# A change to a kernel

A Trainium2 kernel in Tile for eight cores. Each change is traced through the code before it is run; then its result is given, and at the end why.

## The inputs

From the reference program:

~~~python
kernel_name = 'mk_recurrent_d1_jaxref_r2_12dc44'
~~~

The reference program's inputs, by name, type and shape, before any split over the cores:

~~~text
L0_attn_x: bfloat16 [4, 1024, 1024]
L0_attn_qkv_w: bfloat16 [3072, 1024]
L0_attn_qkv_norm_w: bfloat16 [1024]
L0_attn_proj_w: bfloat16 [1024, 1024]
L0_attn_proj_norm_w: bfloat16 [1024]
L0_attn_norm_w: bfloat16 [1024]
L0_attn_s: bfloat16 [16]
L0_ffn_weight: bfloat16 [1024, 1024]
L0_ffn_bias: bfloat16 [1024]
~~~

## The kernel

This version passes the check below.

~~~python
import concourse.bass as bass
from concourse import mybir
from concourse.libnrt import (
    PhysicalAddress,
    get_dma_mask_from_physical,
    logical_to_physical_core_id,
)
from concourse.kernels.custom_comms.operand import DstId, remote_transfer
from concourse.masks import make_identity
F32 = mybir.dt.float32
BF = mybir.dt.bfloat16
U16 = mybir.dt.uint16
ALU = mybir.AluOpType
AF = mybir.ActivationFunctionType
AX = mybir.AxisListType
ET = mybir.EngineType
EPS32 = 1.1920928955078125e-07
NSTEP = 8
def input_shard_spec():
    hg = ("core_b", "hbm")
    return {
        "L0_attn_x": ("core_a", None, None),
        "L0_attn_proj_w": (hg, None),
        "L0_attn_norm_w": (hg,),
        "L0_attn_proj_norm_w": (hg,),
        "L0_attn_s": (hg,),
        "L0_ffn_weight": (hg, None),
        "L0_ffn_bias": (hg,),
    }
def _peers(arm):
    first = arm.logical - arm.logical % 8
    phys = [
        logical_to_physical_core_id(first + r, arm.node_id_4, trn_type="TRN2")
        for r in range(8)
    ]
    return arm.logical % 8, phys
def _split(me, dsts, total):
    per, taken, out = total // len(dsts), 0, {}
    for d in sorted(dsts, key=lambda d: bin(get_dma_mask_from_physical(me, d)).count("1")):
        free = get_dma_mask_from_physical(me, d) & ~taken
        mine = [e for e in range(16) if free >> e & 1][:per]
        assert len(mine) == per
        out[d] = sum(1 << e for e in mine)
        taken |= out[d]
    return [out[d] for d in dsts]
def kernel(tc, ins, outs):
    with tc.manual_schedule():
        _body(tc, ins, outs)
def _body(tc, ins, outs):
    nc = tc.nc
    x = ins["L0_attn_x"]
    qkv_w = ins["L0_attn_qkv_w"]
    proj_w = ins["L0_attn_proj_w"]
    ffn_w = ins["L0_ffn_weight"]
    out = outs[0]
    V, S, G, T = nc.vector, nc.scalar, nc.gpsimd, nc.tensor
    pools = []
    def pool(**kw):
        p = tc.tile_pool(**kw)
        pools.append(p)
        return p.__enter__()
    const = pool(name="const", bufs=1)
    wpool = pool(name="wpool", bufs=1)
    xin = pool(name="xin", bufs=1)
    hpool = pool(name="hpool", bufs=2)
    small = pool(name="small", bufs=4)
    zpool = pool(name="zpool", bufs=4)
    wkeep = pool(name="wkeep", bufs=1)
    wtmp_cm = tc.tile_pool(name="wtmp", bufs=1)
    wtmp = wtmp_cm.__enter__()
    psM = pool(name="psM", bufs=4, space=bass.MemoryType.PSUM)
    psS = pool(name="psS", bufs=2, space=bass.MemoryType.PSUM)
    psO = pool(name="psO", bufs=1, space=bass.MemoryType.PSUM)
    def sb(shape, dt=F32, name=None):
        return const.tile(shape, dt, name=name)
    wh = [[wtmp.tile([128, 1024], BF, name="wh%d_%d" % (j, i)) for i in range(2)] for j in range(3)]
    wn = {j: wkeep.tile([128, 2, 1024], BF, name="wn%d" % j) for j in (3, 4)}
    ffn_v = ffn_w[:, :].rearrange("(a p) d -> p a d", p=128)
    nc.scalar.dma_start(out=wn[3][:, 0, :], in_=ffn_v[:, 0, :])
    s_row = sb([1, 4], BF, "s_row")
    nc.scalar.dma_start(out=s_row[:], in_=ins["L0_attn_s"][:].unsqueeze(0))
    vec = sb([12, 128], BF, "vec")
    bias_bc = sb([128, 256], BF, "bias_bc")
    pid = nc.sync.partition_id()
    hg, bg = pid % 4, pid // 4
    xt = {}
    def load_x(rnd, bb):
        t = xin.tile([128, 1024], BF, name="xt%d" % bb)
        nc.sync.dma_start(out=t[:], in_=x[bb, bass.ds(hg * 128 + rnd * 512, 128), :])
        xt[rnd, bb] = t
    row0, row1 = hg * 256 + bg * 128, hg * 256 - bg * 128 + 128
    def load_qkv(j, i):
        row = row1 + j * 1024 if i else row0 + j * 1024
        nc.sync.dma_start(out=wh[j][i][:], in_=qkv_w[bass.ds(row, 128), :])
    load_x(0, 0)
    nc.sync.dma_start(out=wn[3][:, 1, :], in_=ffn_v[:, 1, :])
    load_x(0, 1)
    for j in range(3):
        load_qkv(j, 0)
    nc.sync.dma_start(out=vec[0:8, :], in_=ins["L0_attn_qkv_norm_w"][:].rearrange("(k p) -> k p", p=128))
    nc.sync.dma_start(out=vec[8:10, :], in_=ins["L0_attn_norm_w"][:].rearrange("(k p) -> k p", p=128))
    nc.sync.dma_start(out=vec[10:12, :], in_=ins["L0_attn_proj_norm_w"][:].rearrange("(k p) -> k p", p=128))
    nc.sync.dma_start(out=bias_bc[:], in_=ins["L0_ffn_bias"][:].partition_broadcast(128))
    bg_v = nc.vector.partition_id() // 4
    bg_s = nc.scalar.partition_id() // 4
    ones = sb([128, 128], F32, "ones")
    V.memset(ones[:], 1.0)
    onesb = sb([128, 128], BF, "onesb")
    V.memset(onesb[:], 1.0)
    mhalf = sb([128, 4], F32, "mhalf")
    V.memset(mhalf[:], -0.5)
    ident = sb([128, 128], BF, "ident")
    make_identity(nc, ident[:])
    iota_t = sb([128, 128], F32, "iota_t")
    G.iota(iota_t[:], pattern=[[1, 128]], base=0, channel_multiplier=0, allow_small_or_imprecise_dtypes=True)
    diff = sb([128, 128], F32, "diff")
    G.iota(diff[:], pattern=[[1, 128]], base=0, channel_multiplier=-1, allow_small_or_imprecise_dtypes=True)
    rev = sb([128, 1], F32, "rev")
    G.iota(rev[:], pattern=[[1, 1]], base=128, channel_multiplier=-1, allow_small_or_imprecise_dtypes=True)
    V.tensor_scalar(out=diff[:], in0=diff[:], scalar1=0.0, scalar2=None, op0=ALU.max)
    QB, VP, SB = [], [], []
    for i in range(2):
        t = sb([128, 2, 2, 2, 128], BF, "QB%d" % i)
        G.memset(t[:], 0.0)
        QB.append(t)
        t = sb([128, 2, 4, 128], BF, "VP%d" % i)
        G.memset(t[:], 0.0)
        VP.append(t)
        t = sb([128, 2, 2, 128], BF, "SB%d" % i)
        G.memset(t[:], 0.0)
        SB.append(t)
    S32 = [sb([128, 2, 2, 64], F32, "S32_%d" % i) for i in range(2)]
    mall = [sb([1, 8, 2], F32, "mall%d" % i) for i in range(3)]
    hT = [[wpool.tile([128, 1028], BF, name="hT%d_%d" % (c, bb)) for bb in range(2)] for c in range(NSTEP)]
    LAST = NSTEP - 1
    yall = [sb([128, 4, 520], BF, "yall%d" % c) for c in range(LAST)]
    yl = [sb([128, 4, 264], BF, "yl%d" % bb) for bb in range(2)]
    dpool = pool(name="dpool", bufs=1, space=bass.MemoryType.DRAM)
    obuf = [dpool.tile([4, 128, 1024], BF, name="obuf%d" % c) for c in range(LAST)]
    ol = [sb([128, 8, 256], BF, "ol%d" % bb) for bb in range(2)]
    groups = [list(range(8))]
    nsem = [3, 4, NSTEP + 1, NSTEP + 1, 7]
    col = tc.collective(
        replica_groups=groups, sems=sum(nsem),
        shared_outs=[t[:] for t in mall] + [t[:] for h in hT for t in h] + [t[:] for t in yall + yl + obuf + ol])
    cc = col.__enter__()
    free_sems = list(cc.sems)
    def take(n):
        r = free_sems[:n]
        del free_sems[:n]
        return r
    sem_m = take(3)
    sem_h = [take(2) for rnd in range(2)]
    sem_y = take(NSTEP + 1)
    sem_o = take(NSTEP + 1)
    slots = {"m": take(1), "h": take(2), "y": take(2), "o": take(2)}
    unsettled = {}
    def slot_of(key):
        (kind, i) = key
        ring = slots[kind]
        for k in [k for k in unsettled if k[0] == kind and (k[1] - i) % len(ring) == 0]:
            settle(k)
        return ring[i % len(ring)]
    def sent(key, slot, n, src):
        unsettled[key] = (slot, n, src)
    def settle(key):
        if key in unsettled:
            slot, n, src = unsettled.pop(key)
            cc.wait_inc(slot, n, acquire_for_writing=[src], block_collective=True)
    def mean_send(i, src):
        slot = slot_of(("m", i))
        for arm in tc.SwitchCoreId([ET.Pool], n=256):
            r, phys = _peers(arm)
            tr = []
            for d, m in zip(phys, _split(phys[r], phys, 16)):
                pa = PhysicalAddress.from_phys(d)
                tr.append(remote_transfer(dst_ids=[DstId(rid=pa.rid, pnc=pa.pnc)], dma_engine_mask=m,
                                          remote_sem=sem_m[i].sem, src=src, dst=mall[i][:, r, :]))
            cc.remote_dma_fused(tr, local_sem=slot)
        sent(("m", i), slot, 16, src)
        cc.wait_inc(sem_m[i], 16, acquire=[mall[i][:]])
    def group_send(key, src, dst_of, sem):
        slot = slot_of(key)
        for arm in tc.SwitchCoreId([ET.Pool], n=256):
            r, phys = _peers(arm)
            me, g0 = phys[r], r - r % 4
            dsts = phys[g0:g0 + 4]
            tr = []
            for d, m in zip(dsts, _split(me, dsts, 16)):
                pa = PhysicalAddress.from_phys(d)
                tr.append(remote_transfer(dst_ids=[DstId(rid=pa.rid, pnc=pa.pnc)], dma_engine_mask=m,
                                          remote_sem=sem.sem, src=src, dst=dst_of(r % 4)))
            cc.remote_dma_fused(tr, local_sem=slot)
        sent(key, slot, 16, src)
    def ln_stats(rnd, bb):
        st = small.tile([128, 2, 6], F32, name="st")
        for i in range(2):
            V.bn_stats(out=st[:, i, :], in_=xt[rnd, bb][:, i * 512:(i + 1) * 512])
        mv = small.tile([128, 2], F32, name="mv")
        V.bn_aggr(out=mv[:], in_=st[:])
        return (mv, *ln_tail(mv[:, 1:2], 1.0))
    def ln_tail(var, scale):
        a = small.tile([128, 2], F32, name="xa")
        V.tensor_scalar(out=a[:, 0:1], in0=var, scalar1=(1.0 + EPS32) * scale, scalar2=EPS32 * 1e-5, op0=ALU.mult, op1=ALU.add)
        V.tensor_scalar(out=a[:, 1:2], in0=var, scalar1=scale, scalar2=1e-5, op0=ALU.mult, op1=ALU.add)
        ap = small.tile([128, 2], F32, name="xap")
        G.tensor_tensor(out=ap[:], in0=a[:], in1=mhalf[:, 0:2], op=ALU.pow)
        return a, ap
    def ln_sum_act(rnd, bb):
        xv = xt[rnd, bb]
        mv = small.tile([128, 2], F32, name="mv")
        sums = small.tile([128, 2], F32, name="xsum")
        junk = new_z()
        jv = junk[:, 0:4, :].rearrange("p k f -> p (k f)")
        S.activation(out=jv, in_=xv[:], func=AF.Copy, accum_out=sums[:, 0:1])
        V.tensor_scalar(out=mv[:, 0:1], in0=sums[:, 0:1], scalar1=1.0 / 1024, scalar2=None, op0=ALU.mult)
        V.tensor_scalar(out=mv[:, 1:2], in0=sums[:, 0:1], scalar1=-1.0 / 1024, scalar2=None, op0=ALU.mult)
        S.activation(out=jv, in_=xv[:], func=AF.Square, bias=mv[:, 1:2], accum_out=sums[:, 1:2])
        return mv, sums
    def ln_ratio(stats, hs, part):
        mv, a, ap = stats
        if part == 0:
            ic = small.tile([128, 2], F32, name="xic")
            V.tensor_scalar(out=ic[:, 0:1], in0=ap[:, 1:2], scalar1=a[:, 0:1], scalar2=ap[:, 0:1], op0=ALU.mult, op1=ALU.mult)
            V.memset(hs[:, 1026:1028], 0.0)
            st_ic[0] = ic
        else:
            ic = st_ic[0]
            V.tensor_copy(out=hs[:, 1024:1025], in_=ic[:, 0:1])
            V.tensor_tensor(out=hs[:, 1025:1026], in0=ic[:, 0:1], in1=hs[:, 1024:1025], op=ALU.subtract)
    st_ic = {}
    def ln_apply(rnd, bb, stats, late=False):
        mv, a, ap = stats
        h = hpool.tile([128, 1024], BF, name="h")
        V.tensor_scalar(out=h[:], in0=xt[rnd, bb][:], scalar1=mv[:, 0:1], scalar2=ap[:, 0:1],
                        op0=ALU.subtract, op1=ALU.mult)
        hs = hpool.tile([128, 1028], BF, name="hsend")
        if not late:
            ln_ratio(stats, hs, 0)
            ln_ratio(stats, hs, 1)
        return h, hs
    def h_transpose(h):
        ps = psM.tile([128, 8, 128], BF, name="psT", tag="mm")
        for k in range(8):
            T.transpose(ps[:, k, :], h[:, k * 128:(k + 1) * 128], ident[:])
        return ps
    def send_h(rnd, bb, hs):
        group_send(("h", 2 * rnd + bb), hs[:], lambda g: hT[g + 4 * rnd][bb][:], sem_h[rnd][bb])
        cc.wait_inc(sem_h[rnd][bb], 16, acquire=[hT[g + 4 * rnd][bb][:] for g in range(4)])
    wq = wpool.tile([128, 8, 256], BF, name="wq")
    wkv = wpool.tile([128, 8, 512], BF, name="wkv")
    wf = wpool.tile([128, 8, 256], BF, name="wf")
    wp = wpool.tile([128, 8, 256], BF, name="wp")
    wT = [wq[:], wkv[:, :, 0:256], wkv[:, :, 256:512], wf[:], wp[:]]
    wabs = {}
    def w_and(j):
        t = wkeep.tile([128, 1024], BF, name="wabs", bufs=3)
        src = wh[j][0][:] if j < 3 else wn[j][:, bass.ds(bg_v, 1), :].rearrange("p a d -> p (a d)")
        V.tensor_scalar(out=t[:].bitcast(U16), in0=src.bitcast(U16), scalar1=0x7FFF, scalar2=None, op0=ALU.bitwise_and)
        wabs[j] = t
    def w_sum(j, dst):
        for i in range(8):
            T.matmul(dst, lhsT=wabs[j][:, i * 128:(i + 1) * 128], rhs=onesb[:, 0:1], start=i == 0, stop=i == 7)
    def w_tr(j, a):
        ps = psM.tile([128, 8, 128], BF, name="psT", tag="mm")
        for k in range(8):
            src = wh[j][a] if j < 3 else wn[j][:, a, :]
            T.transpose(ps[:, k, :], src[:, k * 128:(k + 1) * 128], ident[:])
        return ps
    def w_ev(j, a, ps, eng):
        dst = wT[j][:, :, a * 128:(a + 1) * 128]
        if eng is S:
            S.copy(out=dst, in_=ps[:])
        else:
            V.tensor_copy(out=dst, in_=ps[:])
    def z_act(z, w, inv):
        S.activation(out=z, in_=w, func=AF.Copy, scale=inv, bias=192.0)
    def z_dve(z, w, inv):
        V.tensor_scalar(out=z, in0=w, scalar1=inv, scalar2=192.0, op0=ALU.mult, op1=ALU.add)
    def z_low(z):
        V.tensor_scalar(out=z, in0=z, scalar1=-192.0, scalar2=-1.0, op0=ALU.add, op1=ALU.max)
    def z_high(w, z):
        V.tensor_scalar(out=w, in0=z, scalar1=1.0, scalar2=None, op0=ALU.min)
    def z_high_nw(w, z, nw):
        for k in range(8):
            V.tensor_scalar(out=w[:, k, :], in0=z[:, k, :], scalar1=1.0, scalar2=nw[:, k:k + 1], op0=ALU.min, op1=ALU.mult)
    def new_z():
        return zpool.tile([128, 8, 256], BF, name="z")
    def mean_in(i, lo):
        T.matmul(pacc[:, lo:lo + 16], lhsT=ones[0:1, :], rhs=mall[i][:].rearrange("p r f -> p (r f)"), start=True, stop=True)
        tot = sb([128, 2], F32, "tot%d" % i)
        V.tensor_reduce(out=tot[:], in_=pacc[:, lo:lo + 16].rearrange("p (r f) -> p f r", f=2), axis=AX.X, op=ALU.add)
        return tot
    st = {}
    def warm(n):
        for i in range(n):
            T.matmul(cps[:, 1, :, :].rearrange("p b t -> p (b t)"), lhsT=onesb[:], rhs=wf[:, 0, :], start=True, stop=True)
    def htv(c, bb, k):
        return hT[c][bb][:, k * 128:(k + 1) * 128]
    def new_mm():
        return psM.tile([128, 2, 256], F32, name="mm", tag="mm")
    def qk_mm(c, j, ps, bb):
        for p in range(2):
            for k in range(8):
                T.matmul(ps[:, p, bb * 128:(bb + 1) * 128], lhsT=wT[j][:, k, p * 128:(p + 1) * 128],
                         rhs=htv(c, bb, k), start=k == 0, stop=k == 7)
    def q_ev(c, ps):
        qb = QB[c % 2]
        pv = ps[:].rearrange("q p (b t) -> q (p b) t", b=2)
        qv = qb[:].rearrange("q p b h t -> q (p b) h t")
        V.tensor_copy(out=qv[0:64, :, 0, :], in_=pv[0:64])
        S.copy(out=qv[64:128, :, 1, :], in_=pv[64:128])
        ql = work.tile([128, 2, 2, 128], BF, name="ql")
        V.tensor_tensor(out=ql[:], in0=ps[:].rearrange("q p (b t) -> q p b t", b=2),
                        in1=lamq[:].unsqueeze(2).to_broadcast([128, 2, 2, 128]), op=ALU.mult)
        st["ql", c] = ql
    def k_ev(c, ps):
        kt = work.tile([128, 2, 256], BF, name="kt")
        S.copy(out=kt[:], in_=ps[:])
        st["kt", c] = kt
    def tok_mm(c, j, ps, bb):
        for k in range(8):
            T.matmul(ps[:, bb, :], lhsT=htv(c, bb, k), rhs=wT[j][:, k, :], start=k == 0, stop=k == 7)
    def v_ev(c, ps):
        vp = VP[c % 2]
        vv = bass.AP(vp.tensor, vp[:].offset, [vp[:].ap[0], [256, 4], [192, 2], [1, 64]])
        S.copy(out=vv, in_=ps[:].rearrange("q b (p h e) -> q (b p) h e", p=2, h=2))
    def scores(c):
        last = c == NSTEP - 1
        qb, kt = QB[c % 2], st["kt", c]
        sps = []
        for bb in range(2):
            ps = psS.tile([128, 4, 128], F32, name="sc")
            for p in range(2):
                T.matmul(ps[:, 2 * p:2 * p + 2, :], lhsT=kt[:, p, bb * 128:(bb + 1) * 128],
                         rhs=qb[:, p, bb, :, :], start=True, stop=True)
            sps.append(ps)
        if not last:
            kps = psM.tile([128, 8, 128], BF, name="psT", tag="mm")
            for bb in range(2):
                for p in range(2):
                    T.transpose(kps[:, bb * 2 + p, :], kt[:, p, bb * 128:(bb + 1) * 128], ident[:])
        st["pr"] = []
        for bb in range(2):
            pm = work.tile([128, 4, 128], BF, name="pm", bufs=3)
            V.tensor_tensor(out=pm[:], in0=sps[bb][:], in1=mask[:], op=ALU.mult)
            st["pr"].append(pm)
        if not last:
            kr = work.tile([128, 2, 4, 64], BF, name="kr")
            V.tensor_tensor(out=kr[:], in0=kps[:, 0:4, :].rearrange("q (b p) (h d) -> q b (p h) d", b=2, h=2),
                            in1=lamr[:].unsqueeze(1).unsqueeze(3).to_broadcast([128, 2, 4, 64]), op=ALU.mult)
            st["kr"] = kr
    def ops_mm(c):
        pr, vp, ql, sbd = st["pr"], VP[c % 2], st["ql", c], SB[(c + 1) % 2]
        if c < LAST:
            ops = st["ops"] = psO.tile([128, 2, 2, 128], F32, name="ops")
            dst = [[ops[:, p, bb, :] for p in range(2)] for bb in range(2)]
        else:
            for bb in range(2):
                st["ops", bb] = psO.tile([128, 2, 128], F32, name=("ops", "kvps")[bb])
            dst = [[st["ops", bb][:, p, :] for p in range(2)] for bb in range(2)]
        for bb in range(2):
            for p in range(2):
                for h in range(2):
                    T.matmul(dst[bb][p], lhsT=vp[:, bb, 2 * p + h, :], rhs=pr[bb][:, 2 * p + h, :],
                             start=h == 0, stop=(h == 1 and c == 0))
                if c > 0:
                    T.matmul(dst[bb][p], lhsT=sbd[:, bb, p, :], rhs=ql[:, p, bb, :], start=False, stop=True)
    def kv_mm(c):
        vp, kr = VP[c % 2], st["kr"]
        kvp = psO.tile([128, 2, 2, 128], F32, name="kvps")
        for bb in range(2):
            for p in range(2):
                rhs = bass.AP(vp.tensor, vp[:].offset + bb * 512 + p * 256, [vp[:].ap[0], [192, 2], [1, 64]])
                T.matmul(kvp[:, bb, p, :], lhsT=kr[:, bb, 2 * p:2 * p + 2, :].rearrange("q h d -> q (h d)"),
                         rhs=rhs, start=True, stop=True)
        st["kvp"] = kvp
    def y_scale(c):
        ops = st["ops"]
        ysend = work.tile([128, 520], BF, name="ysend", bufs=4)
        sq = work.tile([128, 2, 2, 128], BF, name="sq")
        S.activation(out=sq[:], in_=ops[:], func=AF.Square)
        for p in range(2):
            V.tensor_scalar(out=ysend[:, p * 256:(p + 1) * 256], in0=ops[:, p, :, :].rearrange("q b t -> q (b t)"),
                            scalar1=nwy[:, p:p + 1], scalar2=None, op0=ALU.mult)
        st["ysend"], st["sq"] = ysend, sq
    def y_scale_last(bb):
        ops = st["ops", bb]
        ysend = work.tile([128, 264], BF, name="ysl", bufs=2)
        sq = work.tile([128, 2, 128], BF, name="sql", bufs=2)
        S.activation(out=sq[:], in_=ops[:], func=AF.Square)
        for p in range(2):
            V.tensor_scalar(out=ysend[:, p * 128:(p + 1) * 128], in0=ops[:, p, :],
                            scalar1=nwy[:, p:p + 1], scalar2=None, op0=ALU.mult)
        return ysend, sq
    def stats_last(bb, ysend, sq):
        sps = psS.tile([128, 2], F32, name="sc")
        for p in range(2):
            T.matmul(sps[:], lhsT=sq[:, p, :], rhs=stw[:, p, :], start=p == 0, stop=p == 1)
        V.tensor_copy(out=ysend[:, 256:258], in_=sps[:])
        V.tensor_tensor(out=ysend[:, 258:260], in0=sps[:], in1=ysend[:, 256:258], op=ALU.subtract)
        V.memset(ysend[:, 260:264], 0.0)
        i = LAST + bb
        group_send(("y", i), ysend[:], lambda g: yl[bb][:, g, :], sem_y[i])
        cc.wait_inc(sem_y[i], 16, acquire=[yl[bb][:]])
    def kv_add(c):
        s_new, kvp = S32[c % 2], st["kvp"]
        for hh in range(2):
            sl = slice(64 * hh, 64 * hh + 64)
            kvs = kvp[sl, :, :, 64 * hh:64 * hh + 64]
            if c == 0:
                V.tensor_copy(out=s_new[sl], in_=kvs)
            else:
                V.tensor_tensor(out=s_new[sl], in0=kvs, in1=st["dec"][sl], op=ALU.add)
    def kv_post(c):
        s_new, sb_new = S32[c % 2], SB[c % 2]
        for hh in range(2):
            sl = slice(64 * hh, 64 * hh + 64)
            G.tensor_copy(out=sb_new[sl, :, :, 64 * hh:64 * hh + 64], in_=s_new[sl])
        dec = small.tile([128, 2, 2, 64], F32, name="dec", bufs=2)
        G.tensor_tensor(out=dec[:], in0=s_new[:], in1=lamT[:].unsqueeze(1).unsqueeze(3).to_broadcast([128, 2, 2, 64]),
                        op=ALU.mult)
        st["dec"] = dec
    def stats_mm(c):
        sq = st["sq"]
        sps = psS.tile([128, 2, 2], F32, name="sc")
        for bb in range(2):
            for p in range(2):
                T.matmul(sps[:, bb, :], lhsT=sq[:, p, bb, :], rhs=stw[:, p, :], start=p == 0, stop=p == 1)
        spf = sps[:].rearrange("q b s -> q (b s)")
        ysend = st["ysend"]
        V.tensor_copy(out=ysend[:, 512:516], in_=spf)
        V.tensor_tensor(out=ysend[:, 516:520], in0=spf, in1=ysend[:, 512:516], op=ALU.subtract)
    def send_y(c):
        group_send(("y", c), st["ysend"][:], lambda g: yall[c][:, g, :], sem_y[c])
        cc.wait_inc(sem_y[c], 16, acquire=[yall[c][:]])
    gs = {}
    fs_of = {}
    def ffn_fs(c, eng):
        fs = small.tile([128, 2], F32, name="fs", bufs=6)
        for bb in range(2):
            eng.tensor_tensor(out=fs[:, bb:bb + 1], in0=hT[c][bb][:, 1024:1025], in1=hT[c][bb][:, 1025:1026], op=ALU.add)
        eng.tensor_tensor(out=fs[:], in0=fs[:], in1=meff[:, 1:2].to_broadcast([128, 2]), op=ALU.mult)
        return fs
    def ffn_ev(c, ps):
        fs = fs_of.pop(c) if c in fs_of else ffn_fs(c, V)
        zf = work.tile([128, 2, 256], F32, name="zf")
        for bb in range(2):
            V.scalar_tensor_tensor(out=zf[:, bb, :], in0=ps[:, bb, :], scalar=fs[:, bb:bb + 1], in1=bias_bc[:],
                                   op0=ALU.mult, op1=ALU.add)
        g = work.tile([128, 2, 256], BF, name="g", bufs=6)
        S.activation(out=g[:], in_=zf[:], func=AF.Silu)
        gs[c] = g
    def rr_chain(c, ya, lo, nb, scaled=True):
        ss = small.tile([128, 2 * nb], F32, name="ss%d" % nb)
        V.tensor_reduce(out=ss[:], in_=ya[:, :, lo:lo + 4 * nb].rearrange("q g (l f) -> q f g l", l=2), axis=AX.XY, op=ALU.add)
        sv_ = ss[:].rearrange("q (b s) -> q b s", s=2)
        r1 = small.tile([128, nb], F32, name="r1%d" % nb)
        V.tensor_scalar(out=r1[:], in0=sv_[:, :, 0], scalar1=cst[:, 2:3], scalar2=1e-6 * EPS32, op0=ALU.mult, op1=ALU.add)
        r2 = small.tile([128, nb], F32, name="r2%d" % nb)
        V.scalar_tensor_tensor(out=r2[:], in0=sv_[:, :, 1], scalar=cst[:, 0:1], in1=r1[:], op0=ALU.mult, op1=ALU.add)
        G.tensor_tensor(out=r2[:], in0=r2[:], in1=mhalf[:, 0:nb], op=ALU.pow)
        if not scaled:
            return r2
        rr = small.tile([128, nb], F32, name="rr%d" % nb)
        G.tensor_tensor(out=rr[:], in0=r2[:], in1=cst[:, 1:2].to_broadcast([128, nb]), op=ALU.mult)
        return rr
    def proj_mm(c, bb, ps):
        ya = yall[c]
        for j in range(8):
            o = (j % 2) * 256 + bb * 128
            T.matmul(ps[:, bb, :], lhsT=ya[:, j // 2, o:o + 128], rhs=wT[4][:, j, :], start=j == 0, stop=j == 7)
    def proj_ev(c, ps, rr):
        g = gs[c]
        tmp = work.tile([128, 2, 256], BF, name="tmp")
        for bb in range(2):
            V.scalar_tensor_tensor(out=tmp[:, bb, :], in0=ps[:, bb, :], scalar=rr[:, bb:bb + 1], in1=g[:, bb, :],
                                   op0=ALU.mult, op1=ALU.mult)
        ob = work.tile([128, 2, 256], BF, name="ob", bufs=4)
        V.tensor_tensor(out=ob[:], in0=tmp[:], in1=xs[:, :, c, :], op=ALU.add)
        return ob
    def send_o(c, ob):
        slot = slot_of(("o", c))
        for arm in tc.SwitchCoreId([ET.Pool, ET.SP], n=256):
            r, phys = _peers(arm)
            pa = PhysicalAddress.from_phys(phys[0])
            (m,) = _split(phys[r], [phys[0]], 8)
            g0 = (r % 4) * 256
            cc.remote_dma_fused([remote_transfer(
                dst_ids=[DstId(rid=pa.rid, pnc=pa.pnc)], dma_engine_mask=m, remote_sem=sem_o[c].sem, src=ob[:],
                dst=obuf[c][2 * (r // 4):2 * (r // 4) + 2, :, g0:g0 + 256].rearrange("b p f -> p b f"))], local_sem=slot)
            if r == 0:
                cc.wait_inc(sem_o[c], 64, acquire=[obuf[c][:]])
                nc.sync.dma_start(out=out[:, c * 128:(c + 1) * 128, :], in_=obuf[c][:])
        sent(("o", c), slot, 8, ob[:])
    def out_last(bb, gl):
        c = LAST
        rr = rr_chain(c, yl[bb], 256, 1, False)
        ps = new_mm()
        for j in range(8):
            o = (j % 2) * 128
            T.matmul(ps[:, 0, :], lhsT=yl[bb][:, j // 2, o:o + 128], rhs=wT[4][:, j, :], start=j == 0, stop=j == 7)
        tmp = work.tile([128, 256], BF, name="tmpl")
        V.scalar_tensor_tensor(out=tmp[:], in0=ps[:, 0, :], scalar=rr[:, 0:1], in1=gl[:, bb, :], op0=ALU.mult, op1=ALU.mult)
        ob = work.tile([128, 256], BF, name="obl")
        V.tensor_tensor(out=ob[:], in0=tmp[:], in1=xs[:, bb, c, :], op=ALU.add)
        i = LAST + bb
        slot = slot_of(("o", i))
        for arm in tc.SwitchCoreId([ET.Pool, ET.SP], n=256):
            r, phys = _peers(arm)
            pa = PhysicalAddress.from_phys(phys[0])
            (m,) = _split(phys[r], [phys[0]], 8)
            cc.remote_dma_fused([remote_transfer(
                dst_ids=[DstId(rid=pa.rid, pnc=pa.pnc)], dma_engine_mask=m, remote_sem=sem_o[i].sem, src=ob[:],
                dst=ol[bb][:, r, :])], local_sem=slot)
            if r == 0:
                cc.wait_inc(sem_o[i], 64, acquire=[ol[bb][:]])
                for bg in range(2):
                    nc.sync.dma_start(
                        out=out[2 * bg + bb, c * 128:(c + 1) * 128, :].rearrange("p (h f) -> p h f", h=4),
                        in_=ol[bb][:, 4 * bg:4 * bg + 4, :])
        sent(("o", i), slot, 8, ob[:])
    def proj_scale():
        tot = mean_in(2, 64)
        V.tensor_scalar(out=meff[:, 2:3], in0=tot[:, 0:1], scalar1=1.0 / (1024 * 1024), scalar2=1e-5, op0=ALU.mult, op1=ALU.max)
        V.reciprocal(out=minv[:, 2:3], in_=meff[:, 2:3])
    def proj_tr():
        zp = new_z()
        st["zp"] = zp
        for a in range(2):
            z_act(zp[:, :, a * 128:(a + 1) * 128], w_tr(4, a)[:], minv[:, 2:3])
    def proj_quant():
        zp = st["zp"]
        z_low(zp[:, :, 0:256])
        z_high(wp[:], zp[:, :, 0:256])
        m3 = sb([128, 1], F32, "m3")
        V.tensor_scalar(out=m3[:], in0=meff[:, 0:1], scalar1=meff[:, 0:1], scalar2=meff[:, 0:1], op0=ALU.mult, op1=ALU.mult)
        V.tensor_scalar(out=cst[:, 0:1], in0=m3[:], scalar1=m3[:, 0:1], scalar2=1.0 / (64 * 1024), op0=ALU.mult, op1=ALU.mult)
        V.tensor_scalar(out=cst[:, 1:2], in0=m3[:], scalar1=meff[:, 2:3], scalar2=0.125, op0=ALU.mult, op1=ALU.mult)
        V.tensor_scalar(out=cst[:, 2:3], in0=cst[:, 0:1], scalar1=EPS32, scalar2=None, op0=ALU.mult)
    cps = psO.tile([128, 2, 2, 128], F32, name="ops")
    T.matmul(cps[:, 0, 0, 0:4], lhsT=onesb[0:1, :], rhs=s_row[:], start=True, stop=True)
    s_neg = sb([128, 4], F32, "s_neg")
    V.tensor_scalar(out=s_neg[:], in0=cps[:, 0, 0, 0:4], scalar1=-1.0, scalar2=None, op0=ALU.mult)
    sc_neg = sb([128, 2], F32, "sc_neg")
    sv = s_neg[:].rearrange("p (a b) -> p a b", b=2)
    V.tensor_copy(out=sc_neg[0:64, :], in_=sv[0:64, :, 0])
    V.tensor_copy(out=sc_neg[64:128, :], in_=sv[64:128, :, 1])
    lamq = sb([128, 2, 128], BF, "lamq")
    lamT = sb([128, 2], F32, "lamT")
    mask = sb([128, 4, 128], F32, "mask")
    lamr = sb([128, 4], F32, "lamr")
    pacc = psO.tile([128, 512], F32, name="kvps")
    meff = sb([128, 3], F32, "meff")
    minv = sb([128, 3], F32, "minv")
    msend = [sb([1, 2], F32, "msend%d" % i) for i in range(3)]
    part = sb([128, 8], F32, "part")
    for t in msend:
        V.memset(t[:], 0.0)
    f0 = w_tr(3, 0)
    w_ev(3, 0, f0, S)
    stx = small.tile([128, 2, 6], F32, name="st")
    for i in range(2):
        V.bn_stats(out=stx[:, i, :], in_=xt[0, 0][:, i * 512:(i + 1) * 512])
    w_and(3)
    mvx = small.tile([128, 2], F32, name="mv")
    V.bn_aggr(out=mvx[:], in_=stx[:])
    st00 = (mvx, *ln_tail(mvx[:, 1:2], 1.0))
    f1 = w_tr(3, 1)
    w_ev(3, 1, f1, S)
    w_sum(3, pacc[:, 3:4])
    V.tensor_copy(out=part[:, 3:4], in_=pacc[:, 3:4])
    T.matmul(cps[0:1, 0, 1, 8:9], lhsT=part[:, 3:4], rhs=ones[:, 0:1], start=True, stop=True)
    V.tensor_copy(out=msend[1][:, 0:1], in_=cps[0:1, 0, 1, 8:9])
    mean_send(1, msend[1][:])
    h00, hs00 = ln_apply(0, 0, st00, late=True)
    qa = w_tr(0, 0)
    hp = h_transpose(h00)
    ln_ratio(st00, hs00, 0)
    w_and(0)
    mv1, sum1 = ln_sum_act(0, 1)
    w_and(1)
    ln_ratio(st00, hs00, 1)
    w_and(2)
    V.tensor_copy(out=hs00[:, 0:1024], in_=hp[:].rearrange("p k t -> p (k t)"))
    send_h(0, 0, hs00)
    w_sum(0, pacc[:, 0:1])
    w_sum(1, pacc[:, 1:2])
    w_sum(2, pacc[:, 2:3])
    V.tensor_copy(out=part[:, 0:3], in_=pacc[:, 0:3])
    T.matmul(cps[0:1, 0, 1, 0:3], lhsT=ones[:, 0:1], rhs=part[:, 0:3], start=True, stop=True)
    a1, ap1 = ln_tail(sum1[:, 1:2], 1.0 / 1024)
    V.tensor_reduce(out=msend[0][:, 0:1], in_=cps[0:1, 0, 1, 0:3], axis=AX.X, op=ALU.add)
    mean_send(0, msend[0][:])
    totF = mean_in(1, 32)
    V.tensor_scalar(out=meff[:, 1:2], in0=totF[:, 0:1], scalar1=1.0 / (1024 * 1024), scalar2=None, op0=ALU.mult)
    V.tensor_scalar(out=minv[:, 1:2], in0=meff[:, 1:2], scalar1=1e-10, scalar2=None, op0=ALU.add)
    V.reciprocal(out=minv[:, 1:2], in_=minv[:, 1:2])
    ka = w_tr(1, 0)
    va = w_tr(2, 0)
    h01, hs01 = ln_apply(0, 1, (mv1, a1, ap1), late=True)
    z = new_z()
    zf_ = z[:]
    z_dve(zf_, wf[:], minv[:, 1:2])
    ln_ratio((mv1, a1, ap1), hs01, 0)
    z_low(zf_)
    ln_ratio((mv1, a1, ap1), hs01, 1)
    z_high(wf[:], zf_)
    for h in range(4):
        S.activation(out=mask[:, h, :], in_=diff[:], func=AF.Exp, scale=s_neg[:, h:h + 1])
    warm(2)
    hp = h_transpose(h01)
    S.copy(out=hs01[:, 0:1024], in_=hp[:].rearrange("p k t -> p (k t)"))
    send_h(0, 1, hs01)
    for p in range(2):
        S.activation(out=lamq[:, p, :], in_=iota_t[:], func=AF.Exp, scale=sc_neg[:, p:p + 1])
    S.activation(out=lamT[:], in_=sc_neg[:], func=AF.Exp, scale=128.0)
    S.activation(out=lamr[:], in_=s_neg[:], func=AF.Exp, scale=rev[:, 0:1])
    G.affine_select(out=mask[:], in_=mask[:], pattern=[[0, 4], [1, 128]], compare_op=ALU.is_ge,
                    fill=0.0, base=0, channel_multiplier=-1)
    vps = psS.tile([128, 12], BF, name="sc")
    T.transpose(vps[:], vec[:], ident[0:12, 0:12])
    vcol = sb([128, 12], F32, "vcol")
    V.tensor_copy(out=vcol[:], in_=vps[:])
    nwq32, nwo32 = vcol[:, 0:8], vcol[:, 8:10]
    stw = sb([128, 2, 2], BF, "stw")
    G.memset(stw[:], 1.0)
    G.tensor_tensor(out=stw[:, :, 1], in0=nwo32, in1=nwo32, op=ALU.mult)
    nwy = sb([128, 2], F32, "nwy")
    G.tensor_tensor(out=nwy[:], in0=nwo32, in1=vcol[:, 10:12], op=ALU.mult)
    cst = sb([128, 4], F32, "cst")
    gate = sb([1, 4], BF, "gate")
    nc.sync.dma_start(out=gate[:, 0:2], in_=hs00[0:1, 0:2])
    load_qkv(0, 1)
    load_qkv(1, 1)
    load_qkv(2, 1)
    nc.sync.dma_start(out=gate[:, 2:4], in_=hs01[0:1, 0:2])
    nc.sync.dma_start(out=wn[4][:], in_=proj_w[:, :].rearrange("(a p) d -> p a d", p=128))
    load_x(1, 1)
    load_x(1, 0)
    xs = wpool.tile([128, 2, NSTEP, 256], BF, name="xs")
    for bb in range(2):
        nc.sync.dma_start(out=xs[:, bb, :, :],
                          in_=x[bb].rearrange("(c p) d -> p c d", p=128)[:, :, bass.ds(hg * 256, 256)])
    def z_of(z, j, i, ps, eng):
        bgr = bg_s if eng is S else bg_v
        lo = bgr * -128 + 128 if i else bgr * 128
        dst = z[:, :, bass.ds(lo, 128)]
        if eng is S:
            z_act(dst, ps[:], minv[:, 0:1])
        else:
            z_dve(dst, ps[:], minv[:, 0:1])
    psf = {}
    warm(2)
    totA = mean_in(0, 16)
    V.tensor_scalar(out=meff[:, 0:1], in0=totA[:, 0:1], scalar1=1.0 / (3072 * 1024), scalar2=1e-5, op0=ALU.mult, op1=ALU.max)
    V.reciprocal(out=minv[:, 0:1], in_=meff[:, 0:1])
    zq, zk, zv = new_z(), new_z(), new_z()
    z_of(zq, 0, 0, qa, S)
    warm(2)
    z_of(zk, 1, 0, ka, S)
    qb = w_tr(0, 1)
    z_of(zq, 0, 1, qb, S)
    z_low(zq[:])
    z_high_nw(wq[:], zq[:], nwq32)
    psf[0] = psS.tile([128, 2, 256], F32, name="sc")
    tok_mm(0, 3, psf[0], 0)
    z_of(zv, 2, 0, va, S)
    kb = w_tr(1, 1)
    z_of(zk, 1, 1, kb, S)
    psf[1] = psS.tile([128, 2, 256], F32, name="sc")
    tok_mm(1, 3, psf[1], 0)
    vb = w_tr(2, 1)
    z_of(zv, 2, 1, vb, S)
    w_and(4)
    z_low(zk[:])
    z_high_nw(wT[1], zk[:], nwq32)
    psf[2] = new_mm()
    tok_mm(2, 3, psf[2], 0)
    psf[3] = new_mm()
    tok_mm(3, 3, psf[3], 0)
    early = 4
    for c in range(early):
        fs_of[c] = ffn_fs(c, G)
    tok_mm(0, 3, psf[0], 1)
    w_sum(4, pacc[:, 4:5])
    V.tensor_copy(out=part[:, 4:5], in_=pacc[:, 4:5])
    tok_mm(1, 3, psf[1], 1)
    T.matmul(cps[0:1, 0, 1, 9:10], lhsT=part[:, 4:5], rhs=ones[:, 0:1], start=True, stop=True)
    V.tensor_copy(out=msend[2][:, 0:1], in_=cps[0:1, 0, 1, 9:10])
    mean_send(2, msend[2][:])
    z_low(zv[:])
    z_high_nw(wT[2], zv[:], nwq32)
    tok_mm(2, 3, psf[2], 1)
    tok_mm(3, 3, psf[3], 1)
    stx = {}
    for bb in (1, 0):
        mvx, smx = ln_sum_act(1, bb)
        stx[bb] = (mvx, *ln_tail(smx[:, 1:2], 1.0 / 1024))
    wtmp_cm.__exit__(None, None, None)
    work = pool(name="work", bufs=2, reuse_waits="tile")
    psq = new_mm()
    qk_mm(0, 0, psq, 0)
    qk_mm(0, 0, psq, 1)
    ffn_ev(0, psf[0])
    q_ev(0, psq)
    ffn_ev(1, psf[1])
    for c in range(NSTEP):
        last = c == LAST
        psk = new_mm()
        qk_mm(c, 1, psk, 0)
        qk_mm(c, 1, psk, 1)
        k_ev(c, psk)
        if last:
            rr = rr_chain(c - 1, yall[c - 1], 512, 2)
            psp = new_mm()
            proj_mm(c - 1, 0, psp)
            proj_mm(c - 1, 1, psp)
        psv = new_mm()
        tok_mm(c, 2, psv, 0)
        tok_mm(c, 2, psv, 1)
        v_ev(c, psv)
        if c == 0:
            ffn_ev(2, psf[2])
            ffn_ev(3, psf[3])
            proj_scale()
        if last:
            send_o(c - 1, proj_ev(c - 1, psp, rr))
        scores(c)
        if c == 0:
            proj_tr()
            psq = new_mm()
            qk_mm(1, 0, psq, 0)
        elif c < early:
            psq = new_mm()
            qk_mm(c + 1, 0, psq, 0)
            qk_mm(c + 1, 0, psq, 1)
            rr = rr_chain(c - 1, yall[c - 1], 512, 2)
        elif last:
            psf[c] = new_mm()
            tok_mm(c, 3, psf[c], 0)
        else:
            psf[c] = new_mm()
            tok_mm(c, 3, psf[c], 0)
            tok_mm(c, 3, psf[c], 1)
            ffn_ev(c, psf[c])
            rr = rr_chain(c - 1, yall[c - 1], 512, 2)
        ops_mm(c)
        if last:
            yy = [y_scale_last(bb) for bb in range(2)]
            for bb in range(2):
                stats_last(bb, *yy[bb])
            tok_mm(c, 3, psf[c], 1)
            ffn_ev(c, psf[c])
            gl = work.tile([128, 2, 256], BF, name="gl", bufs=1)
            V.tensor_scalar(out=gl[:], in0=gs[c][:], scalar1=cst[:, 1:2], scalar2=None, op0=ALU.mult)
            out_last(0, gl)
            out_last(1, gl)
            break
        kv_mm(c)
        y_scale(c)
        kv_add(c)
        if c == 0:
            qk_mm(1, 0, psq, 1)
        elif c < early:
            psp = new_mm()
            proj_mm(c - 1, 0, psp)
        else:
            psq = new_mm()
            qk_mm(c + 1, 0, psq, 0)
        stats_mm(c)
        send_y(c)
        if c >= early:
            qk_mm(c + 1, 0, psq, 1)
        q_ev(c + 1, psq)
        if 0 < c < early:
            proj_mm(c - 1, 1, psp)
        if c < 2:
            h, hs = ln_apply(1, 1 - c, stx[1 - c])
            hp = h_transpose(h)
            S.copy(out=hs[:, 0:1024], in_=hp[:].rearrange("p k t -> p (k t)"))
        if c >= early:
            psp = new_mm()
            proj_mm(c - 1, 0, psp)
            proj_mm(c - 1, 1, psp)
        kv_post(c)
        if c > 0:
            ob = proj_ev(c - 1, psp, rr)
        if c < 2:
            send_h(1, 1 - c, hs)
        if c > 0:
            send_o(c - 1, ob)
        if c == 0:
            proj_quant()
    for key in list(unsettled):
        settle(key)
    col.__exit__(None, None, None)
    for p in reversed(pools):
        p.__exit__(None, None, None)
~~~

## The check

Each version is built for the chip and then run in the instruction-level simulator with its race detector on. The run must end, and the outputs must be finite and agree with the reference within bounds. A version can fail by a data race, a semaphore race, a deadlock, NaN or inf, wrong values, a read of memory that it has not written, or a refusal by the build. The simulator fills memory that was never written with NaN and refuses most reads of bytes that still belong to an earlier tile. Tile gives a tile its slot at its first write; tiles of one tag take their slots in the order in which the code first writes them, while other ready work may be reordered; a deadlock over slots is found when the kernel is built. The race detector takes semaphore waits and drains, with what follows from them, as order. Queue order serves between TensorE's matmuls and transposes, except in the row-tile case below; on another engine it does not order a compute instruction's write after an earlier compute instruction's read, whatever the distance. It also counts as data races, when nothing orders them, two engines on one PSUM bank and 32-partition quadrant, reads included; two matmuls from different row tiles of one tiling mode into one bank and quadrant; and two Pool instructions in which different Q7 cores both read or both write the same 16 partitions, the cores being counted from each operand's start partition. A wait on an engine's compute instruction covers its earlier compute instructions. Most reads of SBUF or PSUM bytes last written under another tensor's name are refused, padding included.

## Change 1, to the kernel above

~~~diff
--- before.py
+++ after.py
@@ -199,24 +199,24 @@
         mv = small.tile([128, 2], F32, name="mv")
         V.bn_aggr(out=mv[:], in_=st[:])
         return (mv, *ln_tail(mv[:, 1:2], 1.0))
-    def ln_tail(var, scale):
+    def ln_tail(var, scale, eng=V):
         a = small.tile([128, 2], F32, name="xa")
-        V.tensor_scalar(out=a[:, 0:1], in0=var, scalar1=(1.0 + EPS32) * scale, scalar2=EPS32 * 1e-5, op0=ALU.mult, op1=ALU.add)
-        V.tensor_scalar(out=a[:, 1:2], in0=var, scalar1=scale, scalar2=1e-5, op0=ALU.mult, op1=ALU.add)
+        eng.tensor_scalar(out=a[:, 0:1], in0=var, scalar1=(1.0 + EPS32) * scale, scalar2=EPS32 * 1e-5, op0=ALU.mult, op1=ALU.add)
+        eng.tensor_scalar(out=a[:, 1:2], in0=var, scalar1=scale, scalar2=1e-5, op0=ALU.mult, op1=ALU.add)
         ap = small.tile([128, 2], F32, name="xap")
         G.tensor_tensor(out=ap[:], in0=a[:], in1=mhalf[:, 0:2], op=ALU.pow)
         return a, ap
-    def ln_sum_act(rnd, bb):
+    def ln_sum_act(rnd, bb, eng):
         xv = xt[rnd, bb]
         mv = small.tile([128, 2], F32, name="mv")
         sums = small.tile([128, 2], F32, name="xsum")
-        junk = new_z()
-        jv = junk[:, 0:4, :].rearrange("p k f -> p (k f)")
+        jv = new_z()[:, 0:4, :].rearrange("p k f -> p (k f)")
         S.activation(out=jv, in_=xv[:], func=AF.Copy, accum_out=sums[:, 0:1])
-        V.tensor_scalar(out=mv[:, 0:1], in0=sums[:, 0:1], scalar1=1.0 / 1024, scalar2=None, op0=ALU.mult)
-        V.tensor_scalar(out=mv[:, 1:2], in0=sums[:, 0:1], scalar1=-1.0 / 1024, scalar2=None, op0=ALU.mult)
-        S.activation(out=jv, in_=xv[:], func=AF.Square, bias=mv[:, 1:2], accum_out=sums[:, 1:2])
-        return mv, sums
+        eng.tensor_scalar(out=mv[:, 0:1], in0=sums[:, 0:1], scalar1=1.0 / 1024, scalar2=None, op0=ALU.mult)
+        eng.tensor_scalar(out=mv[:, 1:2], in0=sums[:, 0:1], scalar1=-1.0 / 1024, scalar2=None, op0=ALU.mult)
+        return mv, sums, jv
+    def ln_sq_act(rnd, bb, mv, sums, jv):
+        S.activation(out=jv, in_=xt[rnd, bb][:], func=AF.Square, bias=mv[:, 1:2], accum_out=sums[:, 1:2])
     def ln_ratio(stats, hs, part):
         mv, a, ap = stats
         if part == 0:
@@ -294,7 +294,7 @@
     st = {}
     def warm(n):
         for i in range(n):
-            T.matmul(cps[:, 1, :, :].rearrange("p b t -> p (b t)"), lhsT=onesb[:], rhs=wf[:, 0, :], start=True, stop=True)
+            T.matmul(cps[:, 1, :, :].rearrange("p b t -> p (b t)"), lhsT=onesb[:], rhs=wn[3][:, 0, 0:256], start=True, stop=True)
     def htv(c, bb, k):
         return hT[c][bb][:, k * 128:(k + 1) * 128]
     def new_mm():
@@ -578,7 +578,8 @@
     hp = h_transpose(h00)
     ln_ratio(st00, hs00, 0)
     w_and(0)
-    mv1, sum1 = ln_sum_act(0, 1)
+    mv1, sum1, jv = ln_sum_act(0, 1, V)
+    ln_sq_act(0, 1, mv1, sum1, jv)
     w_and(1)
     ln_ratio(st00, hs00, 1)
     w_and(2)
@@ -674,17 +675,17 @@
     z_of(zv, 2, 1, vb, S)
     w_and(4)
     z_low(zk[:])
-    z_high_nw(wT[1], zk[:], nwq32)
     psf[2] = new_mm()
     tok_mm(2, 3, psf[2], 0)
     psf[3] = new_mm()
     tok_mm(3, 3, psf[3], 0)
+    w_sum(4, pacc[:, 4:5])
+    V.tensor_copy(out=part[:, 4:5], in_=pacc[:, 4:5])
+    z_high_nw(wT[1], zk[:], nwq32)
     early = 4
     for c in range(early):
         fs_of[c] = ffn_fs(c, G)
     tok_mm(0, 3, psf[0], 1)
-    w_sum(4, pacc[:, 4:5])
-    V.tensor_copy(out=part[:, 4:5], in_=pacc[:, 4:5])
     tok_mm(1, 3, psf[1], 1)
     T.matmul(cps[0:1, 0, 1, 9:10], lhsT=part[:, 4:5], rhs=ones[:, 0:1], start=True, stop=True)
     V.tensor_copy(out=msend[2][:, 0:1], in_=cps[0:1, 0, 1, 9:10])
@@ -694,9 +695,10 @@
     tok_mm(2, 3, psf[2], 1)
     tok_mm(3, 3, psf[3], 1)
     stx = {}
+    sums = {bb: ln_sum_act(1, bb, G) for bb in (1, 0)}
     for bb in (1, 0):
-        mvx, smx = ln_sum_act(1, bb)
-        stx[bb] = (mvx, *ln_tail(smx[:, 1:2], 1.0 / 1024))
+        ln_sq_act(1, bb, *sums[bb])
+        stx[bb] = (sums[bb][0], *ln_tail(sums[bb][1][:, 1:2], 1.0 / 1024, G))
     wtmp_cm.__exit__(None, None, None)
     work = pool(name="work", bufs=2, reuse_waits="tile")
     psq = new_mm()
@@ -745,6 +747,9 @@
             tok_mm(c, 3, psf[c], 1)
             ffn_ev(c, psf[c])
             rr = rr_chain(c - 1, yall[c - 1], 512, 2)
+        if c < 2:
+            settle(("h", c))
+            h, hs = ln_apply(1, 1 - c, stx[1 - c])
         ops_mm(c)
         if last:
             yy = [y_scale_last(bb) for bb in range(2)]
@@ -776,7 +781,6 @@
         if 0 < c < early:
             proj_mm(c - 1, 1, psp)
         if c < 2:
-            h, hs = ln_apply(1, 1 - c, stx[1 - c])
             hp = h_transpose(h)
             S.copy(out=hs[:, 0:1024], in_=hp[:].rearrange("p k t -> p (k t)"))
         if c >= early:
~~~

### Trace

1. The diff, in order.
 - `ln_tail` gains `eng=V`; its two `tensor_scalar` writes to `xa` go through `eng`.
 - `ln_sum_act` takes `eng` for the two `mv` writes, returns `mv, sums, jv`, and keeps only a view of its `z` tile. The Square pass becomes `ln_sq_act`.
 - `warm` reads `wn[3][:, 0, 0:256]` instead of `wf[:, 0, :]`.
 - The call for (0, 1) uses `V`, followed at once by `ln_sq_act`.
 - `w_sum(4, ...)` and its copy to `part[:, 4:5]` move ahead of `z_high_nw(wT[1], ...)` and of the bb=1 `tok_mm`s.
 - The round-1 statistics run both sums first, with their `mv` writes on `G`, then for each bb the square and its tail, the tail on `G`.
 - In the chunk loop, `settle(("h", c))` and `ln_apply(1, 1 - c, ...)` move ahead of `ops_mm(c)` for c = 0, 1.

2. `ln_tail` and names. `V` exists before the `def`, so the default resolves. `ln_stats` and the (0,0) and (0,1) tails pass no engine and stay on VectorE. `ln_sq_act(1, bb, *sums[bb])` passes rnd, bb, mv, sums, jv, five for five. `sums[bb][0]` is `mv` and `sums[bb][1][:, 1:2]` is the Square accumulator. The outer `sums` and `jv` are not free names of any helper, so nothing is shadowed.

3. Is the Pool form legal? Operands of `eng.tensor_scalar` on `G` are `sums`, `mv` and `xa`, all `small` SBUF tiles, F32, with immediate scalars, start partition 0, 128 partitions. The Trainium skill bars GpSimd from PSUM, and none of these is PSUM. The two writes to `a` touch columns 0 and 1, and the following `pow` reads both on the same partitions, so each Q7 core reads only its own partitions. Consecutive Pool instructions do not share partitions across cores here, and Tile adds the waits for ACT-to-Pool and Pool-to-ACT edges.

4. Do the round-1 values stay the same? `mv[:, 0:1]` = sum/1024, `mv[:, 1:2]` = -sum/1024, written before the Square reads `bias=mv[:, 1:2]`. The Square accumulates in `sums[:, 1:2]`, then the tail scales by 1/1024. The sequence per bb is unchanged; only the two bbs interleave.

5. Slots of `z` (4). First writes: junk(0,1) #1, wf's z #2, zq #3, zk #4, zv #5 (takes #1's), junk(1,1) #6, junk(1,0) #7, `zp` #8. Now #6 and #7 are live together. At #6, #2 is free after `z_high(wf[:], zf_)`. #7 can take zq's, released by `z_high_nw(wq[:], ...)`, long before in VectorE order. `zp` at c=0 can take zk's, last read by `z_high_nw(wT[1], ...)`. The dropped tile object is a question: `jv` is still an access pattern on the same tensor, and the release follows all accessors, the later Square among them. No stall.

6. Slots of `small` (4). `mv`: (0,0), (0,1), (1,1), (1,0) makes four. `xsum` has three, `xa` and `xap` four, `xic` four. No tile of these tags has to displace another.

7. Can ACT and Pool wait in a ring? ACT issues Copy(1,1), Copy(1,0), Square(1,1), Square(1,0). Pool computes both `mv` pairs after the copies, then the tail of 1 after its Square. Pool first has `mean_send(2, ...)` with its wait on all cores. That needs `msend[2]`, from TensorE and VectorE work issued earlier in the code, and nothing in it needs the round-1 Copies. Peers reach it in the same way. The chain moves forward only.

8. `warm`. `wn[3][:, 0, :]` is filled by the first scalar-queue DMA, under the same name, well before the first `warm(2)`; `wkeep` never recycles it. Shape is [128, 256] BF against `onesb`, output `cps[:, 1, :, :]`, 256 columns, one bank. The lost wait on `z_high(wf[:], zf_)` raises a question: could a warm matmul now meet VectorE's `tensor_reduce` of `cps[0:1, 0, 1, 0:3]` in the same bank? Tile serialises any two engines on one bank of a tensor, so the warm matmul waits for that read in its own right. The real users of `wf`, `tok_mm(c, 3, ...)`, carry their own dependency on `z_high`.

9. `w_sum(4)` moved. `w_and(4)` is issued on VectorE before `z_low(zk[:])`, so `wabs[4]` is written first. TensorE now runs tok_mm(2,bb 0), tok_mm(3,bb 0), w_sum(4), tok_mm(0,bb 1). The w_sum group opens with `start=i == 0` and closes at i=7 with nothing between in the `pacc` bank. Clearing bits there harms no open group: mean_in(0, 16) is complete and already reduced. `psf[0..3]` lie in other tiles' banks. The final sum still reads `part[:, 4:5]` after the copy.

10. VectorE now holds `z_high_nw(wT[1], ...)` behind `tok_mm(3, 3, psf[3], 0)`. Does that TensorE work need VectorE later? `psf[2]` and `psf[3]` need `mm` slots freed by ACT's `z_of` evacuations, which use `minv` already made and z slots already granted. `hT[c][0]` comes from `send_h(0, 0)`, far earlier on every core. `wT[1]` is first needed by `qk_mm(0, 1, ...)`. No cycle.

11. `settle(("h", c))`. Keys: send_h(0,0) is 0 on slot 0, send_h(0,1) is 1 on slot 1, send_h(1,1) is 3, send_h(1,0) is 2.
 - c=0: key 0 is popped, waiting 16 on slot 0 for `hs00`. Then `ln_apply` writes the third `hsend`, for which hs00's slot is now free. Later `send_h(1, 1)` (key 3) settles key 1 and reuses slot 1.
 - c=1: `settle(("h", 1))` finds no such key and does nothing, but hs01's wait was already issued at c=0, so the fourth `hsend` has hs01's slot. `send_h(1, 0)` (key 2) finds key 0 settled and reuses slot 0.
 - The closing loop settles 3 and 2. Each slot is incremented by 16 and consumed once before reuse, so no wait can be met by another increment.

12. `ln_apply` ahead of `ops_mm`. At c=0 VectorE needs `ap` (Pool, before the loop), `xt[1, 1]` (loaded after `ln_apply(0, 1)` freed it) and key 0's wait, whose Pool predecessors do not need `ops_mm(0)`. `h` takes a slot freed by `h_transpose(h00)` or of h01. `h_transpose(h)` keeps its old place, so the order of `mm` tiles is unchanged. At c=1 `h` still finds a slot: h00's and h01's readers are done, and at most c=0's `h` holds one. `hs[:, 0:1024]` is still written by `S.copy` before the send, and columns 1024 to 1027 by `ln_ratio`.

13. Weighing. No line leaves a read unwritten, a bank unshielded or a slot without an earlier release. The riskiest access is the earlier rewrite of `hsend` while `hs00` may still be leaving the core. It is closed by `cc.wait_inc(slot, n, acquire_for_writing=[src], ...)` inside the new `settle(("h", c))` at c=0, and at c=1 by the settle inside key 3's `slot_of`. The forecast is a run that ends with the reference values.

Verdict before the run: it passes the check (chance of passing: 88 in 100).

### Result

The version passed the check.

## Why change 1 passed

A near version deadlocked:

~~~text
concourse.bass_interp.DeadlockException: Deadlock detected!
Tile hsend_2116 (needed by I-2119, InstMemset from kernel.py::225) is waiting for a slot of tag 'hsend' (without tag= or offset=, a tile's tag is its name) of pool 'hpool' (bufs=2); all of that tag's slots are held by hsend_1175, hsend_562.
If the tiles on a line above must be live at the same time, raise bufs= for their tag or give some of them another tag.
Core 0, ins I-2120, InstTensorCopy from kernel.py::229 deadlocked waiting for instruction I-2119, InstMemset from kernel.py::225 to start in instruction I-2120
[cut]
~~~

From that version to this one:

~~~diff
--- before.py
+++ after.py
@@ -749,4 +749,5 @@
             rr = rr_chain(c - 1, yall[c - 1], 512, 2)
         if c < 2:
+            settle(("h", c))
             h, hs = ln_apply(1, 1 - c, stx[1 - c])
         ops_mm(c)
~~~

The place most likely to break is the third `hsend` tile. `hpool` has `bufs=2`, and `hs00` and `hs01` hold both slots until the settles of their sends. Change 1 lifts `ln_apply(1, 1 - c, ...)` above `ops_mm(c)`, so VectorE meets `V.memset(hs[:, 1026:1028], 0.0)` before `y_scale(0)`, `kv_add(0)` and `stats_mm(0)`.

The near version shows the result: a memset waits for a slot of `hsend` while two older tiles hold both. They are likely `hs00` and `hs01`, at c=0. Without the new line, the next settle of an `h` key is the one inside `send_h(1, 1)`. Pool reaches it only after `send_y(0)` and `kv_post(0)`, and those need the VectorE work now queued behind the memset. That closes the ring.

In the kernel before change 1 `ln_apply` stood after `kv_add(c)`, `send_y(c)` and `q_ev`, so Pool could reach that settle and free `hs01`.

`settle(("h", c))` puts the wait for `hs00`'s send before the memset in code. Its wait runs on Pool behind nothing that needs the memset. At c=1 key 1 is already settled by `send_h(1, 1)`, so the line does nothing. That a tile takes its slot at its first write is in the check's text; that two older tiles still held both slots is in the message; that their last accessors are the settles is read from the code.

On a chip. No chip run of this version is shown, and a pass in the simulator leaves that open.

The trace in hindsight. The forecast was right. Step 11 decided it: key 0 is popped before the third `hsend` is written, and step 12 adds that the wait's Pool predecessors do not need `ops_mm(0)`. Step 13 names the rewrite of `hsend` as a data hazard; the near run shows the line's use is to prevent a slot deadlock.

Step 7 is false in "with its wait on all cores": `cc.wait_inc(sem_m[i], 16, acquire=[mall[i][:]])` has no `block_collective`, so it executes nothing itself and holds later uses of `mall[i]`. Pool does wait in `mean_send(2, ...)` for the settle of key 0 of kind `m`, this core's own slot count of 16, and for the write of `msend[2]`. The step's conclusion stands. The pass settles its doubt about an ACT and Pool ring, and step 5's about `z` slots, for the simulator.

To carry over. When the first write of a rotating tile moves earlier on an engine, find the instruction that releases its slot and check that nothing before that release needs work queued behind the write. A settle of the old send placed before the write, as here, breaks the ring.
